# A change to a kernel

A Trainium2 kernel in raw Bass. Each change is traced through the code before it is run; then its result is given, and at the end why.

## The inputs

From the reference program:

~~~python
kernel_name = 'mk_cond_seq_d2_seqx_r4_9a159a'
~~~

The reference program's inputs, by name, type and shape:

~~~text
x: float32 [64, 64, 256]
cond_1024: float32 [64, 256]
mask_BxS_bf0: bool [64, 64]
L0_cond_Wqkv: float32 [256, 768]
L0_cond_Wproj: float32 [256, 256]
L0_cond_bproj: float32 [256]
L0_cond_W1: float32 [256, 1024]
L0_cond_b1: float32 [1024]
L0_cond_W2: float32 [1024, 256]
L0_cond_b2: float32 [256]
L0_cond_g1: float32 [256]
L0_cond_be1: float32 [256]
L0_cond_g2: float32 [256]
L0_cond_be2: float32 [256]
L0_cond_Wada: float32 [256, 1536]
L0_cond_bada: float32 [1536]
L1_cond_w_adaln1: float32 [512, 256]
L1_cond_b_adaln1: float32 [512]
L1_cond_w_adaln2: float32 [512, 256]
L1_cond_b_adaln2: float32 [512]
L1_cond_wq: float32 [256, 256]
L1_cond_bq: float32 [256]
L1_cond_wk: float32 [256, 256]
L1_cond_bk: float32 [256]
L1_cond_wv: float32 [256, 256]
L1_cond_bv: float32 [256]
L1_cond_wo: float32 [256, 256]
L1_cond_bo: float32 [256]
L1_cond_w1: float32 [1024, 256]
L1_cond_b1: float32 [1024]
L1_cond_w2: float32 [256, 1024]
L1_cond_b2: float32 [256]
~~~

## The kernel

This version passes the check below. Parts that the changes do not touch are left out, as marked.

~~~python
from contextlib import ExitStack
import numpy as np
import concourse.bass as bass
from concourse import mybir
F32 = mybir.dt.float32
F32R = mybir.dt.float32r
BF16 = mybir.dt.bfloat16
U8 = mybir.dt.uint8
ALU = mybir.AluOpType
ACT = mybir.ActivationFunctionType
AX = mybir.AxisListType
P = 128
NSEQ, S, D = 64, 64, 256
H, HD = 16, 16
MLP = 1024
BS = 8
NB = NSEQ // BS
BT = BS * S
NT = BT // P
KT = D // P
MC = MLP // P
PAIRS = P // (2 * HD)
PP = H // 4
VW = 2 * HD
# ... lines 25 to 29 left out
COLS = {}
# ... lines 31 to 36 left out
ROWS = ("bproj_0", "bproj_1", "b2_0", "b2_1")
# ... lines 38 to 41 left out
        self.attn, self.mlp, self.nxt = at(n), at(n - 1), at(n + 1)
# ... lines 43 to 49 left out
def build(nc, a, out):
    with ExitStack() as ctx:
        def sb(name, shape, dt=F32):
            return ctx.enter_context(nc.sbuf_tensor(name, shape, dt))
        def sem(name):
            return ctx.enter_context(nc.semaphore(name))
# ... lines 56 to 63 left out
        wproj = [sb(f"wproj{l}", [P, KT, D]) for l in range(2)]
# ... lines 65 to 67 left out
        mod_mul = sb("mod_mul", [P, 2, 2, KT, NSEQ])
        mod_add = sb("mod_add", [P, 2, 2, KT, NSEQ])
# ... lines 70 to 74 left out
        condT = sb("condT", [P, KT, NSEQ])
        siluT = sb("siluT", [P, KT, NSEQ])
# ... lines 77 to 101 left out
        table_tmp = pad_bf[:, 0:2 * KT * NSEQ].bitcast(F32).rearrange("p (k n) -> p k n", k=KT)
# ... lines 103 to 121 left out
        wad1 = probsT[:, :, :].rearrange("p k n -> p (k n)").rearrange("p (k n) -> p k n", k=KT)
        wad2 = x_attn[0][:, :, :].rearrange("p t d -> p (t d)").rearrange("p (k n) -> p k n", k=KT)
        bada_gates, gates = gated_a[0:NSEQ, :, :], gated_m[0:NSEQ, :, :]
        bank_s = [ctx.enter_context(nc.psum_tensor(f"bank_s{i}", [P, 512], F32)) for i in range(2)]
        bank_t = [ctx.enter_context(nc.psum_tensor(f"bank_t{i}", [P, 512], F32)) for i in range(2)]
        bank_o = [ctx.enter_context(nc.psum_tensor(f"bank_o{i}", [P, 512], F32)) for i in range(2)]
        attn_num = bank_o[1][:, 0:D]
        bank_l = [ctx.enter_context(nc.psum_tensor(f"bank_l{i}", [P, 512], F32)) for i in range(2)]
# ... lines 130 to 132 left out
        gate_dram = nc.dram_tensor("gate_table", [2, NSEQ, D], F32, kind="Internal").ap()
# ... lines 134 to 139 left out
        silu_ready, mods_done, gates_done, fold_done = sem("silu_ready"), sem("mods_done"), sem("gates_done"), sem("fold_done")
        tables_ready, gates_ready = sem("tables_ready"), sem("gates_ready")
        tables1_ready = sem("tables1_ready")
# ... lines 143 to 161 left out
        spread_done, spread_ready = sem("spread_done"), sem("spread_ready")
        attnT_ready = sem("attnT_ready")
# ... lines 164 to 174 left out
        def up_bank(c):
            return bank_o[c - 2] if c in (2, 3) else bank_l[c % 2]
        def recip_bank(n):
            return (bank_l[0] if n == 0 else bank_o[0])[:, D:2 * D]
        def down_bank(m, t):
            return (bank_s if m == LAST or m == LAST - 1 and t >= 2 else bank_l)[t % 2]
        def norm_m_banks(m):
            return bank_t if m == LAST else bank_l
# ... lines 183 to 193 left out
        def row(name):
            return rows[:, ROWS.index(name), :]
        block = ctx.enter_context(nc.Block())
        @block.sync
        def _(sp):
# ... lines 199 to 212 left out
            sp.dma_start(condT[:, :, :], a["condT"].rearrange("(k p) n -> p k n", p=P)).then_inc(cond_loaded, 16)
# ... lines 214 to 223 left out
            sp.dma_start(bada_gates, a["bada_gates"].unsqueeze(0).to_broadcast([NSEQ, 2, D])).then_inc(bada_loaded, 16)
            sp.dma_start(wad1, a["wad1"].rearrange("(k p) n -> p k n", p=P)).then_inc(wad1_loaded, 16)
            sp.dma_start(wad2, a["wad2"].rearrange("(k p) n -> p k n", p=P)).then_inc(wad1_loaded, 16)
            for l in range(2):
                sp.dma_start(wproj[l][:, :, :], a[f"wproj{l}"].rearrange("(k p) n -> p k n", p=P)).then_inc(wproj_loaded[l], 16)
# ... lines 229 to 273 left out
        def _(pe):
            seen = set()
            def first_use(sem_, value=16):
                if sem_.name not in seen:
                    seen.add(sem_.name)
                    pe.wait_ge(sem_, value)
            def norm_transposes(n, xn_done, done, banks, free):
                for part, tiles in enumerate(PARTS):
                    wait(pe, xn_done, NT * n + tiles.stop)
                    for k in range(KT):
                        if part == 0:
                            free(k)
                        for t in tiles:
                            mm = pe.transpose(banks[k][:, t * P:(t + 1) * P], xn[:, t, k * P:(k + 1) * P], ident[:, :])
                        if part == 1:
                            mm.then_inc(done, 1)
            def split_products(out_, lhs, rhs, hi_ready=None, rest_ready=None):
                terms = ((0, 0), (1, 0), (0, 1))
                passes = [(k, w, x) for k in range(KT) for w, x in terms[:2]] + [(k, *terms[2]) for k in range(KT)]
                for i, (k, w, x) in enumerate(passes):
                    if hi_ready and x == 0 and w == 0:
                        wait(pe, hi_ready[0], hi_ready[1] + k + 1)
                    if rest_ready and i == 2 * KT:
                        wait(pe, *rest_ready)
                    mm = pe.matmul(out_, lhs(k, w, x), rhs(k, w, x), start=(i == 0), stop=(i == len(passes) - 1))
                return mm
            def transposes_a(n, after_step=None):
                def free(k):
                    if after_step is not None:
                        wait(pe, shifted, BS * after_step + 7 + k)
                norm_transposes(n, xn_done_a, xnT_done_a, bank_s, free)
            def transposes_m(m):
                def free(k):
                    if m == LAST:
                        wait(pe, probsT_ready, BS * (m + 1))
                    elif m > 0:
                        wait(pe, *down_read(m - 1, 3 + k))
                norm_transposes(m, xn_done_m, xnT_done_m, norm_m_banks(m), free)
            def first_queries_and_keys():
                outs = [(bank, c * D + j * P) for j in range(KT) for c, bank in enumerate((q_bank[j], k_bank[j]))]
                pe.wait_ge(mod_mul_a, KT)
                for k in range(KT):
                    for w, done in enumerate((wqkv_hi[0], wqkv_lo[0])):
                        pe.wait_ge(done, k + 1)
                        if w == 0:
                            pe.wait_ge(hi_done_a, k + 1)
                        for bank, at in outs:
                            pe.matmul(bank[:, :], wqkv[w][:, k, at:at + P], xm[0][:, k, :], start=(k == w == 0), stop=False)
                pe.wait_ge(lo_done_a, KT)
                for bank, at in outs:
                    for k in range(KT):
                        mm = pe.matmul(bank[:, :], wqkv[0][:, k, at:at + P], xm[1][:, k, :], start=False, stop=(k == KT - 1))
                    mm.then_inc(qk_done, 1)
            def qkv(n, l, st_mlp):
                if n == 0:
                    first_queries_and_keys()
                first_use(wqkv_hi[l], KT)
                first_use(wqkv_lo[l], KT)
                wait(pe, mod_mul_a, KT * (n + 1))
                for j in range(KT if n > 0 else 0):
                    for c, bank in enumerate((q_bank[j], k_bank[j])):
                        at = c * D + j * P
# ... lines 336 to 341 stand in the diff
                        wait(pe, q_act, 4 * n + 2)
                    if t == 3:
                        wait(pe, k_act, 2 * n + 2)
                    split_products(v_at[t], lambda k, w, x: xm[x][:, k, t * P:(t + 1) * P], lambda k, w, x: wqkv[w][:, k, 2 * D:3 * D]).then_inc(v_done, 1)
            def scores(n, l, b, g):
                if g == 0:
                    wait(pe, q_act, 4 * n + 4)
                    wait(pe, k_act, 2 * n + 2)
                    wait(pe, k_dve, 2 * n + 2)
                    if l == 1:
                        wait(pe, pad_ready, b + 1)
                    else:
                        first_use(const_loaded, 32)
                else:
                    wait(pe, shifted, BS * n + 2 * g)
                for u in range(2):
                    r = slice(u * S, (u + 1) * S)
                    if l == 0:
                        dst, mask = bank_s[u][:, :].rearrange("p (x k) -> p x k", k=S), causal[r, :].unsqueeze(1).to_broadcast([S, H // 2, S])
                    else:
                        dst = bank_s[u][:, :].rearrange("p (s x k) -> p s x k", s=2, k=S)
                        mask = pad_bf[r, g * P:(g + 1) * P].rearrange("p (s k) -> p s k", s=2).unsqueeze(2).to_broadcast([S, 2, H // 4, S])
                    pe.matmul(dst, both_halves[r, :], mask, start=True, stop=False)
                for s in (2 * g, 2 * g + 1):
                    for j in range(KT):
                        for u in range(2):
                            r, at, last = slice(u * S, (u + 1) * S), (s % 2 * KT + j) * P, s % 2 == 1 and j == KT - 1
                            mm = pe.matmul(bank_s[u][:, at:at + P].rearrange("p (e k) -> p e k", e=2), qsel[r, j, s, :, :].rearrange("p a q -> p (a q)"),
                                           kpar[r, j, :, s * S:(s + 1) * S], start=False, stop=last)
                            if last:
                                mm.then_inc(scores_done, 1)
            def probs_transposes(n, x):
                wait(pe, probs_ready, BS * n + x + 1)
                if x < 2:
                    wait(pe, v_act, 8 * n + 6 + 2 * x)
                    if n == 0:
                        pe.wait_ge(v_dve, 4)
                        pe.wait_ge(v_first, 2 + 2 * x)
                    else:
                        wait(pe, v_dve, 8 * n + 2 + 2 * x)
                else:
                    wait(pe, probsT_ready, BS * n + x - 1)
                for i in range(4):
                    mm = pe.transpose(bank_t[x % 2][:, i * P:(i + 1) * P], probs_of(n, x)[:, i * P:(i + 1) * P], ident[:, :])
                mm.then_inc(probsT_done, 1)
            def spread_recips(n, t):
# ... lines 388 to 394 stand in the diff
                    wait(pe, *proj_read(n - 1, NT))
                    wait(pe, gelu_done, MC * (n - 1) + 3)
                for s in range(2):
                    mm = pe.transpose(recip_bank(n)[:, s * P:(s + 1) * P], wide[:, s * H // 2:(s + 1) * H // 2, :].rearrange("p h d -> p (h d)"), ident[:, :])
                mm.then_inc(spread_done, 1)
            def pv(n, t):
                wait(pe, probsT_ready, BS * n + 2 * t + 2)
                wait(pe, attnT_ready, NT * n + t)
                if t == 0 and n > 0:
                    wait(pe, gelu_done, MC * (n - 1) + 4)
                for s in range(2):
                    for a in range(2):
                        for pp in range(PP):
                            to, at = a * P + s * S, (s * KT + pp // 2) * P + a * S
                            mm = pe.matmul(attn_num[pp * VW:(pp + 1) * VW, to:to + S], vals[:, 2 * t + s, pp, a, :], probsT[:, pp % 2, at:at + S], start=True, stop=True)
                mm.then_inc(pv_done, 1)
            def project(n, l, t):
                first_use(wproj_loaded[l])
                if n == t == 0:
                    pe.wait_ge(gates_ready, 2)
                elif n == 0:
                    wait(pe, *proj_read(n, t))
                wait(pe, attnT_ready, NT * n + t + 1)
                for k in range(KT):
                    mm = pe.matmul(bank_o[0][:, 0:D], attnT[:, k, t * P:(t + 1) * P], wproj[l][:, k, :], start=(k == 0), stop=(k == KT - 1))
                mm.then_inc(proj_done, 1)
            def up(m, l, c):
                if c == 2:
                    wait(pe, *proj_read(m, NT))
                elif c == 3 and m < 2 * NB - 1:
                    wait(pe, v_act, 8 * (m + 1) + 4)
                    wait(pe, v_dve, 8 * (m + 1))
                elif c == 3:
                    wait(pe, attnT_ready, NT * (m + 1))
                else:
                    wait(pe, gelu_done, MC * m + {4: 1, 5: 2, 6: 5, 7: 6}[c])
                split_products(up_bank(c)[:, :], lambda k, w, x: w1[w][:, k, c * P:(c + 1) * P], lambda k, w, x: xm[x][:, k, :]).then_inc(up_done, 1)
            def up_first_two(m, l):
                first_use(w1_hi[l], KT)
                first_use(w1_lo[l], KT)
                wait(pe, mod_mul_m, KT * (m + 1))
                if m == LAST:
                    wait(pe, *down_read(m - 1, 2))
                for k in range(KT):
                    wait(pe, hi_done_m, KT * m + k + 1)
                    for c in range(2):
                        for w in range(2):
                            pe.matmul(bank_l[c][:, :], w1[w][:, k, c * P:(c + 1) * P], xm[0][:, k, :], start=(k == w == 0), stop=False)
                for c in range(2):
                    for k in range(KT):
                        if c == 0:
                            wait(pe, lo_done_m, KT * m + k + 1)
                        mm = pe.matmul(bank_l[c][:, :], w1[0][:, k, c * P:(c + 1) * P], xm[1][:, k, :], start=False, stop=(k == KT - 1))
                    mm.then_inc(up_done, 1)
            def down(m, l, t, first=0, end=MC):
                bank = down_bank(m, t)
                if first == 0 and m == LAST:
                    wait(pe, *down_read(m, max(t - 1, 0)))
                elif first == 0 and m == LAST - 1 and t >= 2:
                    wait(pe, shifted, BS * (m + 2))
                elif first == 0 and t >= 2:
                    wait(pe, *down_read(m, t - 1))
                elif first == 0:
                    wait(pe, gelu_done, MC * m + 7 + t)
                for c in range(first, end):
                    if t == 0 and m == LAST and c >= 6:
                        wait(pe, hid_lo_dve, c - 5)
                    elif t == 0:
                        wait(pe, hid_lo_done, MC * m + c + 1)
                        first_use(w2_lo[l], MC)
                    for x, w in ((0, 0), (0, 1), (1, 0)):
                        mm = pe.matmul(bank[:, 0:D], hid[x][:, c, t * P:(t + 1) * P], w2[w][:, c, :], start=(c == x == w == 0), stop=(c == MC - 1 and x == 1))
                if end == MC:
                    mm.then_inc(down_done, 1)
            def keep_busy(bank, operand, count):
                for _ in range(count):
                    pe.matmul(bank[:, 0:P], operand, operand, start=True, stop=True)
            def mods(bank, weights, vec):
                for i, w in enumerate(weights):
                    for j in range(KT):
                        for k in range(KT):
                            o0 = (i * KT + j) * NSEQ
                            mm = pe.matmul(bank[:, o0:o0 + NSEQ], w[:, k, j * P:(j + 1) * P], vec[:, k, :], start=(k == 0), stop=(k == KT - 1))
                mm.then_inc(mods_done, 1)
            def mods_m0_and_gates():
                pe.wait_ge(wada_loaded, 16)
                pe.wait_ge(tables_ready, 1)
                mods(bank_l[0], [wada[:, :, at * D:(at + 1) * D] for at in (4, 3)], siluT)
                for g, at in enumerate((2, 5)):
# ... lines 484 to 496 stand in the diff
            keep_busy(bank_l[1], cond, 8)
            pe.wait_ge(silu_ready, 1)
            pe.wait_ge(wada_a_loaded, 16)
            mods(bank_l[0], [wada[:, :, at * D:(at + 1) * D] for at in (1, 0)], siluT)
            pe.wait_ge(ident_loaded, 16)
            transposes_a(0)
            keep_busy(bank_l[1], cond, 10)
            def first_attention():
# ... lines 505 to 511 stand in the diff
                def product(t):
# ... lines 513 to 518 stand in the diff
                project(0, 0, 0)
                product(1)
                scores(0, 0, 0, 3)
                transposes(2)
                project(0, 0, 1)
                product(2)
                transposes_a(1, after_step=0)
# ... lines 526 to 531 stand in the diff
                    probs_transposes(n, 2 * t)
                    probs_transposes(n, 2 * t + 1)
                def product(t):
                    pv(n, t)
                    spread_recips(n, t)
                down(m, lm, 0)
                transposes(1)
                down(m, lm, 1, 0, 4)
                product(1)
                transposes(2)
                project(n, l, 1)
                product(2)
                transposes(3)
                project(n, l, 2)
                product(3)
                down(m, lm, 1, 4, MC)
                project(n, l, 3)
# ... lines 549 to 557 stand in the diff
                    if n == 0:
                        pe.wait_ge(zeroed, 1)
                        first_attention()
                        return
                if st.mlp:
                    m, lm, bm = st.mlp
                if not st.attn:
                    transposes_m(m)
                    down(m - 1, lm, 3, 3, MC)
                    up_first_two(m, lm)
                    for c in range(2, MC):
                        up(m, lm, c)
                    for t in range(NT):
                        down(m, lm, t)
                    return
                scores(n, l, b, 0)
                if st.mlp:
                    up_first_two(m, lm)
                    for c in range(2, MC // 2):
                        up(m, lm, c)
                scores(n, l, b, 1)
                def both(what, g):
                    for s in (2 * g, 2 * g + 1):
                        what(n, s)
                both(probs_transposes, 0)
                if st.mlp:
                    up(m, lm, 4)
                    up(m, lm, 5)
                scores(n, l, b, 2)
                pv(n, 0)
                spread_recips(n, 0)
                if st.mlp:
                    up(m, lm, 6)
                    up(m, lm, 7)
                project(n, l, 0)
                scores(n, l, b, 3)
                if n == LAST:
                    last_attention(n, l, m, lm)
                    return
                if st.mlp:
                    down(m, lm, 0)
                both(probs_transposes, 1)
                if st.mlp:
                    down(m, lm, 1, 0, 4)
                pv(n, 1)
                spread_recips(n, 1)
                if st.mlp:
                    down(m, lm, 1, 4, MC)
# ... lines 606 to 625 left out
            bv_wide = cols[:, COLS["bv"][0]:COLS["bv"][0] + KT].unsqueeze(2).to_broadcast([P, KT, P])
# ... lines 627 to 629 left out
        def _(dve):
# ... lines 631 to 634 left out
            def variances(n, part, st_, mv, ve, done, aggr, var, read):
# ... lines 636 to 642 left out
                dve.tensor_scalar(ve[:, tiles.start:tiles.stop], mv[:, tiles.start:tiles.stop, 1], EPS, None, ALU.add).then_inc(var, 1)
# ... lines 644 to 647 left out
            def modulate(n, l, b, norm, banks, xnT_done, mul, add, last=None, soon=False):
                if last:
                    wait(dve, *last)
                def times(k):
# ... lines 652 to 654 left out
                    factor = mod_mul[:, l, norm, k, bass.ds(BS * b, BS)].unsqueeze(2).to_broadcast([P, BS, S])
                    dve.tensor_tensor(tmp, src, factor, ALU.mult).then_inc(mul, 1)
                def plus(k):
                    wait(dve, mul, KT * n + k + 1)
                    tmp = tmp_mod[:, k, :].rearrange("p (s q) -> p s q", q=S)
                    term = mod_add[:, l, norm, k, bass.ds(BS * b, BS)].unsqueeze(2).to_broadcast([P, BS, S])
                    dve.tensor_tensor(tmp, tmp, term, ALU.add).then_inc(add, 1)
# ... lines 662 to 695 left out
            def keys(n, l):
                wait(dve, qk_done, 4 * n + 4)
                for e, name in enumerate(("even", "odd")):
                    if l == 0:
                        i = dve.tensor_scalar(kpar[:, 1, e, :], k_bank[1][:, :], col(name), None, ALU.mult)
                    else:
                        i = dve.tensor_scalar(kpar[:, 1, e, :], k_bank[1][:, :], col("bk", 1), col(name), ALU.add, ALU.mult)
# ... lines 703 to 721 left out
            def row_sums(n, g):
                for x in (2 * g, 2 * g + 1):
                    wait(dve, probs_ready, BS * n + x + 1)
                    dve.tensor_reduce(sums[:, g % 2, :, x % 2, :], probs_of(n, x).rearrange("p (x e k) -> p x e k", e=2, k=S), AX.X, ALU.add).then_inc(sums_done, 1)
# ... lines 726 to 739 left out
            def add_projection(n, l, b, t):
# ... lines 741 to 751 left out
                    src = bank_o[0][:, 0:D]
                wait(dve, res_a_ready, NT * n + t + 1)
                if n == 0:
                    wait(dve, attn_out, NT - 1)
                wait(dve, x_stored, 16 * (n - 1))
                dve.tensor_tensor(x_attn[n % 2][:, t, :], src, x_in[n % 2][:, t, :], ALU.add).then_inc(attn_out, 1)
            def add_down(m, l, b, t):
                wait(dve, down_done, NT * m + t + 1)
                if l == 0:
                    wait(dve, gate_m_loaded, 32 * (b + 1))
                    wait(dve, mlp_out, NT * m + max(t - 1, 0))
                    dve.tensor_tensor(gated_m[:, t % 2, :], down_bank(m, t)[:, 0:D], gate_m[:, t, :], ALU.mult).then_inc(down_gated, 1)
                    return
                wait(dve, res_m_ready, NT * m + t + 1)
                if m == NB and t == 0:
                    wait(dve, mlp_out, NT * NB)
                dve.tensor_tensor(x_attn[m % 2][:, t, :], down_bank(m, t)[:, 0:D], x_attn[m % 2][:, t, :], ALU.add).then_inc(mlp_out, 1)
            dve.wait_ge(setup_exp, 1)
            dve.tensor_scalar(siluT[:, :, :], siluT[:, :, :], 1.0, None, ALU.add).then_inc(setup_dve, 1)
            dve.wait_ge(setup_dve, 1)
            dve.reciprocal(siluT[:, :, :], siluT[:, :, :]).then_inc(setup_dve, 1)
            dve.wait_ge(setup_dve, 2)
            dve.tensor_tensor(siluT[:, :, :], siluT[:, :, :], condT[:, :, :], ALU.mult).then_inc(silu_ready, 1)
            stats_a(0)
            normalise_a(0)
            dve.wait_ge(cols_loaded, 16)
            for i, name in enumerate(("bada_sc_a", "bada_sc_m", "sc1_1", "sc2_1")):
                at = COLS[name][0]
                dve.tensor_scalar(col1[:, 2 * i:2 * i + 2], cols[:, at:at + 2], 1.0, None, ALU.add).then_inc(setup_dve, 1)
            def table_l0(norm, g, be, sh):
                earlier = 6 + 4 * norm
                for k in range(KT):
                    sc_ps = bank_l[0][:, k * NSEQ:(k + 1) * NSEQ]
                    one = col1[:, 2 * norm + k:2 * norm + k + 1]
                    dve.tensor_scalar(mod_mul[:, 0, norm, k, :], sc_ps, one, col(g, k), ALU.add, ALU.mult).then_inc(setup_dve, 1)
                    dve.tensor_scalar(table_tmp[:, k, :], sc_ps, one, col(be, k), ALU.add, ALU.mult).then_inc(setup_dve, 1)
                for k in range(KT):
                    sh_ps = bank_l[0][:, (KT + k) * NSEQ:(KT + k + 1) * NSEQ]
                    dve.wait_ge(setup_dve, earlier + 2 * k + 2)
                    i = dve.scalar_tensor_tensor(out=mod_add[:, 0, norm, k, :], in0=sh_ps, scalar=col(sh, k), in1=table_tmp[:, k, :], op0=ALU.add, op1=ALU.add)
                i.then_inc(tables_ready, 1)
            def table_m0_and_gates():
                dve.wait_ge(mods_done, 2)
                dve.wait_ge(tables_ready, 1)
                table_l0(1, "g2", "be2", "bada_sh_m")
                dve.wait_ge(gates_done, 1)
                dve.wait_ge(bada_loaded, 16)
                for g in range(2):
                    dve.tensor_tensor(gates[:, g, :], bank_o[0][0:NSEQ, g * D:(g + 1) * D], bada_gates[:, g, :], ALU.add).then_inc(gates_ready, 1)
# ... lines 801 to 807 stand in the diff
            dve.wait_ge(tables_ready, 1)
            modulate_a(0, 0, 0, soon=True)
            rest(0, hi_done_a, lo_done_a)
            stats_a(1)
            keys(0, 0)
            wait(dve, xnT_done_a, KT)
            normalise_a(1)
            dve.wait_ge(zeroed, 1)
            def first_attention():
                table_m0_and_gates()
                row_sums(0, 0)
# ... lines 819 to 825 stand in the diff
                shift(0, 4)
                shift(0, 5)
                add_projection(0, 0, 0, 0)
                divide(0, 1)
                row_sums(0, 2)
                recips(0, 2)
                tile_stats_m(0, 0)
                shift(0, 6)
                shift(0, 7)
                divide(0, 2)
                add_projection(0, 0, 0, 1)
                row_sums(0, 3)
                recips(0, 3)
                modulate_a(1, 0, 1)
                add_projection(0, 0, 0, 2)
                divide(0, 3)
                rest(1, hi_done_a, lo_done_a)
                tile_stats_m(0, 1)
                tile_stats_m(0, 2)
                variances_m(0, 0)
# ... lines 846 to 851 stand in the diff
                add_projection(n, l, b, 0)
                tile_stats_m(n, 0)
                shift(n, 6)
                shift(n, 7)
                row_sums(n, 1)
                recips(n, 1)
                row_sums(n, 2)
                recips(n, 2)
                add_down(m, lm, bm, 0)
                divide(n, 1)
                row_sums(n, 3)
                recips(n, 3)
                add_projection(n, l, b, 1)
                tile_stats_m(n, 1)
                divide(n, 2)
                add_projection(n, l, b, 2)
                tile_stats_m(n, 2)
                variances_m(n, 0)
                divide(n, 3)
                add_projection(n, l, b, 3)
                tile_stats_m(n, 3)
                variances_m(n, 1)
                add_down(m, lm, bm, 1)
            def step(st):
                m = None
                if st.mlp:
                    m, lm, bm = st.mlp
                if not st.attn:
                    normalise_mlp(m, m)
                    add_down(m - 1, lm, bm - 1, 2)
                    modulate(m, lm, bm, 1, norm_m_banks(m), xnT_done_m, mod_mul_m, mod_add_m, soon=True)
                    rest(m, hi_done_m, lo_done_m)
                    add_down(m - 1, lm, bm - 1, 3)
                    for c in (6, 7):
                        wait(dve, hid_hi_done, MC * m + c + 1)
                        dve.tensor_tensor(hid[1][:, c, :], hid_full[:, c % 4, :], hid[0][:, c, :].bitcast(F32), ALU.subtract).then_inc(hid_lo_dve, 1)
                    for t in range(NT):
                        add_down(m, lm, bm, t)
                    return
                n, l, b = st.attn
                if st.mlp:
                    normalise_mlp(m, n)
                if n > 0:
                    keys(n, l)
                if n == 1:
                    dve.wait_ge(tables_ready, 3)
                    dve.wait_ge(tables1_ready, 1)
                if st.mlp:
                    modulate(m, lm, bm, 1, bank_l, xnT_done_m, mod_mul_m, mod_add_m, (lo_done_a, KT * (n + 1)))
# ... lines 901 to 966 left out
        def _(act):
# ... lines 968 to 986 left out
                act.wait_ge(v_done, t + 1)
                src = v_at[t][S:2 * S, :].rearrange("p (a b e d) -> p a b e d", a=PP, b=2, e=2)
                for e in range(2):
                    dst = vals[e * S:(e + 1) * S, 2 * t + 1, :, :, e * HD:(e + 1) * HD]
                    act.activation(dst, src[:, :, :, e, :], ACT.Copy).then_inc(v_first, 1)
            def exps(n, s):
                wait(act, shifted, BS * n + s + 1)
                act.activation(probs_of(n, s), probs_of(n, s), ACT.Exp, scale=SCALE).then_inc(probs_ready, 1)
            def read_probsT(n, s):
                wait(act, probsT_done, BS * n + s + 1)
                wait(act, pv_done, NT * n + s // 2)
                act.activation(probsT[:, s % 2, :], bank_t[s % 2][:, :], ACT.Copy).then_inc(probsT_ready, 1)
            def widen(n, g):
                wait(act, recip_ready, NT * n + g + 1)
                wait(act, spread_done, NT * n + g)
                act.activation(wide[:, :, :], recip[:, :].unsqueeze(2).to_broadcast([P, H, HD]), ACT.Copy).then_inc(wide_ready, 1)
            def read_spread(n, t):
                wait(act, spread_done, NT * n + t + 1)
                wait(act, attnT_ready, NT * n + t)
                act.activation(spread[:, :, :].rearrange("p a (s q) -> p s a q", s=2), recip_bank(n).rearrange("p (s a q) -> p s a q", s=2, a=2), ACT.Copy).then_inc(spread_ready, 1)
            def load_gelu():
                act.wait_ge(pool_const, 1)
                act.activation(gelu_carrier[:, :], half_neg[:, 0:1], ACT.Gelu)
            def gelu(m, l, c):
                wait(act, up_done, MC * m + c + 1)
                wait(act, hid_lo_done, MC * m + c - 3)
                act.activation(hid_full[:, c % 4, :], up_bank(c)[:, :], ACT.Gelu, bias=col(f"b1_{l}", c)).then_inc(gelu_done, 1)
            def hidden_hi(m, c):
                if m == c == 0:
                    for done in (wqkv_lo[0], w1_lo[0]):
                        act.wait_ge(done, KT)
                    act.wait_ge(mods_done, 2)
                    act.wait_ge(gates_done, 1)
                wait(act, gelu_done, MC * m + c + 1)
                if c == 0:
                    wait(act, down_done, NT * m)
                act.activation(hid[0][:, c, :], hid_full[:, c % 4, :], ACT.Copy).then_inc(hid_hi_done, 1)
            def modulated_hi(n, add, hi, read=None):
                if read:
                    wait(act, *read)
                for k in range(KT):
                    wait(act, add, KT * n + k + 1)
                    act.activation(xm[0][:, k, :], tmp_mod[:, k, :], ACT.Copy).then_inc(hi, 1)
            def weights_hi(stages, w, loaded, hi):
                act.wait_ge(loaded, 16 * KT)
                for k in range(KT):
                    act.activation(w[0][:, k, :], stages[:, k, :], ACT.Copy).then_inc(hi, 1)
            def w2_rounded(l, chunks=(0, 4)):
                act.wait_ge(w2_loaded[l], 16)
# ... lines 1036 to 1042 stand in the diff
                        sc_ps = bank_l[1][:, (2 * norm * KT + k) * NSEQ:(2 * norm * KT + k + 1) * NSEQ]
                        sh_ps = bank_l[1][:, ((2 * norm + 1) * KT + k) * NSEQ:((2 * norm + 1) * KT + k + 1) * NSEQ]
                        act.activation(mod_mul[:, 1, norm, k, :], sc_ps, ACT.Identity, bias=col1[:, 4 + 2 * norm + k:5 + 2 * norm + k])
                        i = act.activation(mod_add[:, 1, norm, k, :], sh_ps, ACT.Identity, bias=col(sh, k))
                i.then_inc(tables1_ready, 1)
            act.wait_ge(cond_loaded, 16)
            act.activation(siluT[:, :, :], condT[:, :, :], ACT.Exp, scale=-1.0).then_inc(setup_exp, 1)
            act.wait_ge(cols_loaded, 16)
            for e, name in enumerate(("even", "odd")):
                act.activation(bk_par[:, e:e + 1], col("bk"), ACT.Identity, scale=col(name)).then_inc(bk_ready, 1)
            for j in range(KT):
                for x, name in enumerate(("pair0", "pair1")):
                    act.activation(bq_par[:, 2 * j + x:2 * j + x + 1], col("bq", j), ACT.Identity, scale=col(name)).then_inc(bk_ready, 1)
            weights_hi(stage_wqkv[0], wqkv, wqkv_loaded[0], wqkv_hi[0])
            modulated_hi(0, mod_add_a, hi_done_a)
            act.wait_ge(bk_ready, 6)
            act.wait_ge(zeroed, 1)
            def first_attention():
                widen(0, 1)
                read_probsT(0, 2)
                read_probsT(0, 3)
                read_spread(0, 1)
                exps(0, 4)
                exps(0, 5)
                widen(0, 2)
                read_probsT(0, 4)
                read_probsT(0, 5)
                read_spread(0, 2)
                exps(0, 6)
                exps(0, 7)
                read_probsT(0, 6)
                read_probsT(0, 7)
                widen(0, 3)
                read_spread(0, 3)
                modulated_hi(1, mod_add_a, hi_done_a)
            def last_attention(n):
                exps(n, 4)
                exps(n, 5)
                read_probsT(n, 2)
                read_probsT(n, 3)
                widen(n, 1)
                exps(n, 6)
                read_spread(n, 1)
                exps(n, 7)
                read_probsT(n, 4)
                read_probsT(n, 5)
                widen(n, 2)
                read_spread(n, 2)
                read_probsT(n, 6)
                read_probsT(n, 7)
                widen(n, 3)
                read_spread(n, 3)
            def step(st):
                if st.mlp:
                    m, lm, bm = st.mlp
                if not st.attn:
                    load_gelu()
                    modulated_hi(m, mod_add_m, hi_done_m)
                    for c in range(MC):
                        gelu(m, lm, c)
                        hidden_hi(m, c)
                    return
                n, l, b = st.attn
                queries(n, l, 0)
                keys(n, l)
                queries(n, l, 1)
                values(n, 0)
                values(n, 1)
                if st.mlp:
                    modulated_hi(m, mod_add_m, hi_done_m, (v_done, NT * (n + 1)))
                values(n, 2)
                values(n, 3)
                if n == 0:
                    first_odd_values(2)
                exps(n, 0)
                if n == 0:
                    first_odd_values(3)
                exps(n, 1)
                if n == 0:
# ... lines 1122 to 1128 stand in the diff
                if st.mlp:
                    gelu(m, lm, 0)
                    gelu(m, lm, 1)
                    hidden_hi(m, 0)
                    hidden_hi(m, 1)
                    gelu(m, lm, 2)
                read_probsT(n, 0)
                read_probsT(n, 1)
                if st.mlp:
                    gelu(m, lm, 3)
                    hidden_hi(m, 2)
                    gelu(m, lm, 4)
# ... lines 1141 to 1146 stand in the diff
                    gelu(m, lm, 5)
                read_spread(n, 0)
                if st.mlp:
                    hidden_hi(m, 4)
                    hidden_hi(m, 5)
                    for c in (6, 7):
                        gelu(m, lm, c)
                        hidden_hi(m, c)
                    exps(n, 2)
                    exps(n, 3)
                if n == 0:
                    first_attention()
                    return
                if n == LAST:
                    last_attention(n)
                    return
                for g in range(2, BS // 2):
                    if g == 3:
                        widen(n, 2)
                    read_probsT(n, 2 * g - 2)
                    read_probsT(n, 2 * g - 1)
                    if g == 2:
                        widen(n, 1)
                        exps(n, 4)
                        exps(n, 5)
                    read_spread(n, g - 1)
                    if g == 2:
                        exps(n, 6)
                        exps(n, 7)
                    if n == NB - 1 and g == 2:
                        act.wait_ge(v_done, NT * NB)
                        weights_hi(stage_wqkv[1], wqkv, wqkv_loaded[1], wqkv_hi[1])
                    if n == NB and g == 2:
                        act.wait_ge(up_done, MC * NB)
                        weights_hi(stage_w1[1], w1, w1_loaded[1], w1_hi[1])
                widen(n, 3)
                read_probsT(n, 6)
                read_probsT(n, 7)
                read_spread(n, 3)
                if st.nxt:
                    modulated_hi(st.nxt[0], mod_add_a, hi_done_a)
            schedule(step)
        @block.gpsimd
        def _(pool):
            def rstd(n, part, ve, out_, var, xn_done, done):
                at = slice(PARTS[part].start, PARTS[part].stop)
                wait(pool, var, 2 * n + part + 1)
                wait(pool, xn_done, NT * n)
# ... lines 1195 to 1199 left out
            def residual(i, l, b, kind, tiles=range(NT)):
                x, gate, loaded, ready, gated, bias, xn_done = ((x_in[i % 2], gate_a, gate_a_loaded, res_a_ready, bias_a, row(f"bproj_{l}"), xn_done_a) if kind == "a" else
                                                                (x_attn[i % 2], gate_m, gate_m_loaded, res_m_ready, bias_m, row(f"b2_{l}"), xn_done_m))
# ... lines 1203 to 1205 left out
                for t in tiles:
# ... lines 1207 to 1209 left out
                    pool.tensor_tensor(x[:, t, :], x[:, t, :], gate_bias[:, t % 2, :] if l == 0 else bias, ALU.add).then_inc(ready, 1)
            def add_gated(m, t):
                wait(pool, down_gated, NT * m + t + 1)
                wait(pool, res_m_ready, NT * m + t + 1)
                pool.tensor_tensor(x_attn[m % 2][:, t, :], gated_m[:, t % 2, :], x_attn[m % 2][:, t, :], ALU.add).then_inc(mlp_out, 1)
            def add_first(t):
                wait(pool, proj_gated, t + 1)
                wait(pool, res_a_ready, t + 1)
                pool.tensor_tensor(x_attn[0][:, t, :], gated_a[:, t % 2, :], x_in[0][:, t, :], ALU.add).then_inc(attn_out, 1)
# ... lines 1219 to 1243 left out
            def step(st):
# ... lines 1245 to 1252 left out
                if n == NB:
                    pool.wait_ge(tables_ready, 3)
# ... lines 1255 to 1296 left out
def kernel(**inputs):
# ... lines 1298 to 1316 left out
    arrays = {
        "x": v["x"].reshape(NSEQ * S, D),
        "pad": v["mask_BxS_bf0"].reshape(-1),
        "condT": v["cond_1024"].T,
# ... lines 1321 to 1326 left out
        "wad1": L1["w_adaln1"].T, "wad2": L1["w_adaln2"].T,
# ... lines 1328 to 1335 left out
    out = nc.dram_tensor("out", (NSEQ * S, D), F32, kind="ExternalOutput").ap()
    build(nc, aps, out)
    r = run_bass_kernel_spmd(nc, [{f"in_{k_}": x for k_, x in arrays.items()}], core_ids=[0])
    return r.results[0]["out"].reshape(NSEQ, S, D)
~~~

## The check

Each version is built for the chip and then run in the instruction-level simulator with its race detector on. The run must end, and the outputs must be finite and agree with the reference within bounds. A version can fail by a data race, a semaphore race, a deadlock, NaN or inf, wrong values, a read of memory that it has not written, or a refusal by the build. The simulator fills memory that was never written with NaN and refuses most reads of bytes that still belong to an earlier tile.

## Change 1, to the kernel above

~~~diff
--- before.py
+++ after.py
@@ -336,6 +336,9 @@
                         split_products(bank[:, :], lambda k, w, x: wqkv[w][:, k, at:at + P], lambda k, w, x: xm[x][:, k, :],
                                        *(((hi_done_a, KT * n), (lo_done_a, KT * (n + 1))) if j == c == 0 else ())).then_inc(qk_done, 1)
                 if st_mlp:
+                    if n == 1:
+                        pe.wait_ge(tables_ready, 3)
+                        pe.wait_ge(tables1_ready, 1)
                     transposes_m(st_mlp[0])
                 for t in range(NT):
                     if t == 2:
@@ -388,7 +391,7 @@
                 wait(pe, wide_ready, NT * n + t + 1)
                 wait(pe, spread_ready, NT * n + t)
                 if n == 0:
-                    pe.wait_ge(tables_ready, 3)
+                    pe.wait_ge(tables_ready, 2)
                 elif t > 0:
                     wait(pe, *proj_read(n, t))
                 else:
@@ -484,13 +487,14 @@
                     for k in range(KT):
                         mm = pe.matmul(bank_o[0][0:NSEQ, g * D:(g + 1) * D], siluT[:, k, :], wada[:, k, at * D:(at + 1) * D], start=(k == 0), stop=(k == KT - 1))
                 mm.then_inc(gates_done, 1)
-            def mods_l1_and_fold():
+            def mods_l1(norm):
                 pe.wait_ge(wad1_loaded, 32)
-                mods(bank_l[1], [w[:, :, h * D:(h + 1) * D] for w in (wad1, wad2) for h in range(2)], condT)
+                mods(bank_l[1][:, 2 * norm * KT * NSEQ:], [(wad1, wad2)[norm][:, :, h * D:(h + 1) * D] for h in range(2)], condT)
+            def fold():
                 first_use(wproj_loaded[1])
-                pe.wait_ge(tables_ready, 2)
+                pe.wait_ge(tables1_ready, 1)
                 for k in range(KT):
-                    mm = pe.matmul(bank_l[0][:, 0:D], bv_wide[:, k, :], wproj[1][:, k, :], start=(k == 0), stop=(k == KT - 1))
+                    mm = pe.matmul(bank_l[1][:, 0:D], bv_wide[:, k, :], wproj[1][:, k, :], start=(k == 0), stop=(k == KT - 1))
                 mm.then_inc(fold_done, 1)
             cond = condT[:, :, :].rearrange("p k s -> p (k s)")
             pe.wait_ge(cond_loaded, 16)
@@ -505,7 +509,7 @@
                 scores(0, 0, 0, 0)
                 mods_m0_and_gates()
                 scores(0, 0, 0, 1)
-                mods_l1_and_fold()
+                mods_l1(0)
                 def transposes(t):
                     probs_transposes(0, 2 * t)
                     probs_transposes(0, 2 * t + 1)
@@ -513,6 +517,7 @@
                     pv(0, t)
                     spread_recips(0, t)
                 transposes(0)
+                mods_l1(1)
                 scores(0, 0, 0, 2)
                 product(0)
                 transposes(1)
@@ -526,6 +531,7 @@
                 transposes(3)
                 project(0, 0, 2)
                 product(3)
+                fold()
                 project(0, 0, 3)
             def last_attention(n, l, m, lm):
                 def transposes(t):
@@ -549,9 +555,6 @@
                 down(m, lm, 2)
                 down(m, lm, 3, 0, 3)
             def step(st):
-                if st.mlp and st.mlp[0] == 0:
-                    pe.wait_ge(tables_ready, 3)
-                    pe.wait_ge(tables1_ready, 1)
                 if st.attn:
                     n, l, b = st.attn
                     qkv(n, l, st.mlp)
@@ -801,7 +804,7 @@
             def fold():
                 dve.wait_ge(fold_done, 1)
                 dve.wait_ge(rows_loaded, 16)
-                dve.tensor_tensor(row("bproj_1"), bank_l[0][:, 0:D], row("bproj_1"), ALU.add).then_inc(tables_ready, 1)
+                dve.tensor_tensor(row("bproj_1"), bank_l[1][:, 0:D], row("bproj_1"), ALU.add).then_inc(tables_ready, 1)
             dve.wait_ge(setup_dve, 6)
             dve.wait_ge(mods_done, 1)
             table_l0(0, "g1", "be1", "bada_sh_a")
@@ -819,7 +822,6 @@
                 recips(0, 0)
                 shift(0, 2)
                 shift(0, 3)
-                fold()
                 row_sums(0, 1)
                 recips(0, 1)
                 divide(0, 0)
@@ -846,6 +848,7 @@
                 add_projection(0, 0, 0, 3)
                 tile_stats_m(0, 3)
                 variances_m(0, 1)
+                fold()
             def last_attention(n, l, b, m, lm, bm):
                 divide(n, 0)
                 shift(n, 5)
@@ -1036,7 +1039,7 @@
                 for c in chunks:
                     act.activation(w2[0][:, c:c + 4, :], stage_w2[:, c:c + 4, :], ACT.Copy).then_inc(w2_hi[l], 4)
             def tables_l1():
-                act.wait_ge(mods_done, 3)
+                act.wait_ge(mods_done, 4)
                 act.wait_ge(setup_dve, 6)
                 for norm, sh in enumerate(("sh1_1", "sh2_1")):
                     for k in range(KT):
@@ -1122,7 +1125,6 @@
                     weights_hi(stage_w1[0], w1, w1_loaded[0], w1_hi[0])
                     w2_rounded(0, (0,))
                     widen(0, 0)
-                    w2_rounded(0, (4,))
                 if n == NB + 1:
                     act.wait_ge(down_done, NT * NB)
                     w2_rounded(1)
@@ -1141,6 +1143,7 @@
                 else:
                     exps(n, 2)
                     exps(n, 3)
+                    w2_rounded(0, (4,))
                     tables_l1()
                 if st.mlp:
                     hidden_hi(m, 3)
~~~

### Trace

1. The diff, in order.
 - PE `qkv`: at n == 1, waits `tables_ready` 3 and `tables1_ready` 1 now stand just before `transposes_m`.
 - PE `spread_recips`: at n == 0 the wait on `tables_ready` drops from 3 to 2 (recip_bank(0) = bank_l[0] columns 256–511).
 - PE `mods_l1_and_fold` splits into `mods_l1(norm)` (bank_l[1], `mods_done`, wad1/wad2) and `fold()` (bank_l[1] columns 0–255, formerly bank_l[0]; waits `tables1_ready` 1).
 - PE `first_attention`: `mods_l1(0)` after scores 1, `mods_l1(1)` after `transposes(0)`, `fold()` after `product(3)`.
 - PE `step`: its two waits at the head are removed.
 - DVE: `fold` reads bank_l[1] and moves from after `shift(0, 3)` to the end of `first_attention`.
 - ACT: `tables_l1` waits `mods_done` 4; `w2_rounded(0, (4,))` moves from after `widen(0, 0)` to after `exps(n, 3)`.

2. Columns of `mods_l1`. `bank_l[1][:, 2 * norm * KT * NSEQ:]` starts at 0 for norm 0 and 2·2·64 = 256 for norm 1. Inside `mods`, o0 = (i·2+j)·64 gives 0, 64, 128, 192. Absolute columns are 0–255 and 256–511. ACT reads scale at (2·norm·2+k)·64, so 0, 64 and 256, 320, and shift at 128, 192 and 384, 448. These agree with h = 0 then h = 1 of wad1 and wad2. The open-ended slice is narrowed again by explicit columns, so every output is [128, 64] within one 2 KiB bank.

3. Does the later start flag harm the first half? `start=(k == 0)` clears written bits for the whole bank. The Trainium skill's PSUM page says that bits are cleared and data kept. Norm 0 groups have all reached k = 1 before norm 1 begins, so nothing still accumulates there. Their data stays for ACT.

4. Count of `mods_done`: setup mods 1, `mods_m0_and_gates` 2, `mods_l1(0)` 3, `mods_l1(1)` 4. `act.wait_ge(mods_done, 4)` therefore covers both halves. DVE waits for 1 and 2 still name the same calls, as does the 2 in `hidden_hi`.

5. Are the weights alive when read? wad1 is a view of probsT. `read_probsT(0, 0)` overwrites probsT after `probsT_done` 1, which comes from `transposes(0)`. `mods_l1(0)` precedes that on PE, and the TensorE page says matmuls complete in program order. So wad1 has been consumed. `mods_l1(1)` comes after the transposes, but `(wad1, wad2)[1]` touches only wad2.

6. wad2 is x_attn[0]. Its first new writer is `add_first(0)` on Pool, behind `wait(pool, proj_gated, t + 1)`. That rests on a projection product, and `project(0, 0, 0)` stands on PE after `mods_l1(1)`. `add_projection` with n == 0 is likewise behind the projection. Layout: 4·256 = 1024 floats against KT·512 = 1024. The later read is still ahead of the overwrite.

7. bank_l[0] with the weaker wait. `tables_ready` goes to 1 in table_l0(0), to 2 in table_l0(1), to 3 in `fold`. PE writes mods_m0 into bank_l[0] 0–255, and DVE reads them in table_l0(1). `spread_recips(0, 0)` writes the same bank at 256–511, so a bank conflict is the question. Value 2 is set by the last `scalar_tensor_tensor`. Its waits reach setup_dve 6+4+2k+2 = 12 and 14, covering the other four reads of this table, and its k = 0 predecessor precedes it on the in-order engine. The old fold product started in this same bank on value 2. The fold, the only reader that needed 3, has left the bank. Later t values wait `spread_ready`, so ACT's reads are ordered too.

8. bank_l[1] over its life: PE keep_busy (never read), mods_l1 halves, ACT reads, PE fold, DVE read, PE `transposes_m(0)`. ACT to fold: `pe.wait_ge(tables1_ready, 1)`, incremented by the last of the eight activations on a strict FIFO engine. Fold to DVE: `fold_done`. DVE to the next PE writer: `pe.wait_ge(tables_ready, 3)` in `qkv`. Between fold and that wait stand `project(0, 0, 3)`, in bank_o[0], and the n = 1 query and key products in q_bank and k_bank.

9. Could q_bank or k_bank be bank_l? Their definitions are left out. However, `transposes_m` for 0 < m < LAST writes bank_l directly after those products, with only the `down_read` waits to free the bank, with no q_act or k_act. That placement is consistent only with other banks. Values for n = 1 come after the moved wait in any case.

10. The removed head waits fired when `st.mlp[0] == 0`, which is n = 1. `first_attention` printed for n = 0 has no mlp. The new test sits under `if st_mlp:` with n == 1, so it fires in the same step. DVE still has its own two waits at n == 1 and Pool its `tables_ready` 3 at n == NB, so the later write of `row("bproj_1")` remains guarded by the same values before layer 1 uses it.

11. Can ACT and PE wait on each other? ACT at n = 0: odd values 2 and 3, exps 0 and 1, widen, read_probsT 0 and 1, exps 2 and 3, w2 chunk 4, tables_l1, read_spread. `transposes(0)` needs probs_ready 2, v_act 8, v_dve 4 and v_first 4, all produced before ACT reaches read_probsT. `mods_l1(1)` then needs only loads, so value 4 arrives. `product(0)` on PE needs `wide_ready` 1, already issued. `fold()` after product(3) needs ACT work finished before read_spread(0, 0).

12. DVE cycle: its `fold()` waits for PE `fold`, which stands before `project(0, 0, 3)`. DVE's preceding `add_projection(0, 0, 0, 3)` needs that project, which does not depend on DVE's fold. PE at n = 1 waits for 3 after q and k products, and DVE reaches fold without needing n = 1 work. `setup_dve` 6 is long met.

13. w2 chunk 4 is now rounded later. ACT reads stage_w2[4:8] and writes w2[0][4:8]; `w2_hi` still gets 4 and then 4. The instructions it now follows depend on scores 0 and 1, the DVE shifts and PE transposes. Pool's low-part code and the stage's aliases are left out. Pool's rstd for n = 1 had to precede chunk 4 already, since DVE runs `normalise_a(1)` before any shift. No printed line in the new window needs the chunk, and `down` still waits `first_use(w2_lo[l], MC)`.

14. Fold operands: bv_wide comes from cols and `wproj[1]` is behind `first_use(wproj_loaded[1])`; both are persistent inputs. DVE reads one PSUM input and one SBUF row, legal as before, writing fp32 to SBUF.

15. No fault is found. The riskiest new access is the fold product in bank_l[1] over columns that ACT reads, closed by `pe.wait_ge(tables1_ready, 1)` before and `pe.wait_ge(tables_ready, 3)` before `transposes_m` after. Residual doubt lies in the unprinted alias of stage_w2 and Pool's order. The forecast is a pass.

Verdict before the run: it passes the check (chance of passing: 87 in 100).

### Result

The version passed the check.

## Why change 1 passed

A near version failed with a data race:

~~~text
PsumBankConflict: PSUM bank conflict (core 0): Activation READ(bank_l0) and the earlier PE WRITE(bank_l0) both use PSUM bank 6, partitions 0-31, and nothing orders them: the earlier instruction is PE instruction #270 and engine Activation is only synchronized with PE instructions through #268.
Prior Instruction I-573 :  PE Matmult out=[dt.float32@bank_l0_set:[[512, 128], [1, 256]]] in=[dt.float32@wproj1_set+256:[[512, 128], [1, 256]], dt.float32@cols_set+37:[[50, 128], [0, 128]]] start_tensor_calc=False stop_tensor_calc=True tile_size=(128, 128) tile_position=(0, 0)  update:S[fold_done]++1
[cut]
~~~

From that version to this one:

~~~diff
--- before.py
+++ after.py
@@ -493,7 +493,7 @@
             def fold():
                 first_use(wproj_loaded[1])
-                pe.wait_ge(tables_ready, 2)
+                pe.wait_ge(tables1_ready, 1)
                 for k in range(KT):
-                    mm = pe.matmul(bank_l[0][:, 0:D], bv_wide[:, k, :], wproj[1][:, k, :], start=(k == 0), stop=(k == KT - 1))
+                    mm = pe.matmul(bank_l[1][:, 0:D], bv_wide[:, k, :], wproj[1][:, k, :], start=(k == 0), stop=(k == KT - 1))
                 mm.then_inc(fold_done, 1)
             cond = condT[:, :, :].rearrange("p k s -> p (k s)")
@@ -805,5 +805,5 @@
                 dve.wait_ge(fold_done, 1)
                 dve.wait_ge(rows_loaded, 16)
-                dve.tensor_tensor(row("bproj_1"), bank_l[0][:, 0:D], row("bproj_1"), ALU.add).then_inc(tables_ready, 1)
+                dve.tensor_tensor(row("bproj_1"), bank_l[1][:, 0:D], row("bproj_1"), ALU.add).then_inc(tables_ready, 1)
             dve.wait_ge(setup_dve, 6)
             dve.wait_ge(mods_done, 1)
~~~

The place most easily broken is where `fold()` now stands on PE, right after `product(3)`. That product ends in `spread_recips(0, 3)`, which writes `recip_bank(0)`, columns 256 to 511 of bank_l[0]. ACT's `read_spread` then reads them after `wait(act, spread_done, NT * n + t + 1)`. That wait covers the transposes but nothing PE issues after them.

In the near version the fold product still wrote `bank_l[0][:, 0:D]`. The columns are disjoint but the bank is the same. The message fits: I-573 is the k = 1 fold matmul (`wproj1_set+256`, `update:S[fold_done]++1`), PE #270, while Activation was synchronized only through #268, just before the two fold matmuls. The ACT reader is not named; it is likely `read_spread(0, 3)`.

Here the product goes to `bank_l[1][:, 0:D]`, and the ACT readers of that bank before it are the eight activations of `tables_l1`. The last one increments `tables1_ready`, and `pe.wait_ge(tables1_ready, 1)` holds the fold until then. DVE's read follows `fold_done`, and PE waits `tables_ready` 3 before `transposes_m(0)` reuses the bank.

The rule, that different columns of one bank and quadrant still conflict across engines, is on the Trainium skill's PSUM page; the message names only the bank and the partitions.

On a chip. No chip run of this version is shown, and a pass in the simulator leaves that open.

The trace in hindsight. The forecast was right. Step 8 decided it, by following bank_l[1] through `tables1_ready`, `fold_done` and `tables_ready` 3; step 7 supports it, noting that the fold "has left the bank". Step 7 did not spell out the near version's pair, the fold against ACT's spread read of bank_l[0]. Recounted: `mods_done` reaches 4, `table_l0(1)` waits for 12 and 14, and both weight views hold 1024 floats per partition. Step 9 inferred the q and k banks, whose definitions are left out, step 6 relied on unprinted `proj_gated` code, and step 13 on unprinted Pool code and stage aliases. The pass settles those doubts for the simulator's check only.

To carry over. When a PE product is moved later on its queue, list every engine still reading any column of its target PSUM bank at the new place. Check that each of those reads, not only the reads of the same columns, is ordered against the product, for instance by a wait on PE that covers the last of them or by the reader's own wait for the product's increment.
